# A change to a kernel

A Trainium2 kernel in raw Bass. Each change is traced through the code before it is run; then its result is given, and at the end why.

## The inputs

From the reference program:

~~~python
kernel_name = 'mk_gnn_ffn_d1_gnn_r16_7a6314'
~~~

The reference program's inputs, by name, type and shape:

~~~text
x: float32 [3125, 256]
src: int32 [103125]
dst: int32 [103125]
L0_gnn_W1: float32 [256, 256]
L0_gnn_b1: float32 [256]
L0_gnn_W2: float32 [256, 256]
L0_gnn_b2: float32 [256]
L0_gnn_prelu_a: float32 []
L0_ffn_gate_w: float32 [256, 8]
L0_ffn_gate_b: float32 [8]
L0_ffn_W1: float32 [8, 256, 512]
L0_ffn_b1: float32 [8, 512]
L0_ffn_W2: float32 [8, 512, 256]
L0_ffn_b2: float32 [8, 256]
~~~

## The kernel

This version passes the check below. Parts that the changes do not touch are left out, as marked.

~~~python
from contextlib import ExitStack
import concourse.bass as bass
from concourse import mybir
ALU = mybir.AluOpType
ACT = mybir.ActivationFunctionType
AX = mybir.AxisListType
F32 = mybir.dt.float32
F16 = mybir.dt.float16
I32 = mybir.dt.int32
U32 = mybir.dt.uint32
P = 128
GROUP = 5
STRIP_GROUPS = 25
CHUNK = 32
WINDOW = 256
SRC_BITS = 12
FEATURE_SCALE = 1024.0
HALF_TOP = 16384.0
LN_EPS = 1e-5
TOP = 2
class Tally:
    def __init__(self):
        self.n = 0
    def one(self):
        self.n += 1
        return 1
def gnn_moe_kernel(nc, x, src, dst, gW1, gb1, gW2, gb2, prelu_a, gate_w, gate_b, W1, b1, W2, b2, out):
    N, D = x.shape
    E = src.shape[0]
    NE, _, H = W1.shape
    NT = -(-N // P)
    TAIL = N - (NT - 1) * P
    NG = N // GROUP
    NS = NG // STRIP_GROUPS
    SROWS = GROUP * STRIP_GROUPS
    GC = GROUP * NT
    NPAD = NT * P
    FB = D // P
    HB = H // P
    CH_ROW = 26
    EROW = CH_ROW * CHUNK
    EPARTS = 125
    NCHUNK = CH_ROW * EPARTS
    EFULL = E // EROW
    EREST = E - EFULL * EROW
    assert N == NG * GROUP and NG == NS * STRIP_GROUPS and SROWS == 125 and EPARTS * EROW > E
    NO_EDGE = float(4095 * 4096)
    QUADS = [(q, min(4, STRIP_GROUPS - q)) for q in range(0, STRIP_GROUPS, 4)]
    TGROUPS = [(0, 7), (7, 6), (13, 6), (19, 6)]
    BLOCKS = [(b, 4) for b in range(0, NT - 5, 4)] + [(NT - 5, 3), (NT - 2, 2)]
    HALVES = [(0, 13), (13, NS)]
    CAP = NPAD
    ETILES = (TOP * N + NE * (P - 1)) // P
    with ExitStack() as ctx:
        def sb(name, shape, dt):
            return ctx.enter_context(nc.sbuf_tensor(name, shape, dt))
        def sig(name):
            return ctx.enter_context(nc.semaphore(name))
        word_dram = nc.dram_tensor("edge_words", [NCHUNK * CHUNK + WINDOW], F32, kind="Internal").ap()
        win_dram = nc.dram_tensor("windows", [NCHUNK, WINDOW], F32, kind="Internal").ap()
        shared_dram = nc.dram_tensor("counts_src_side_then_rows", [NE * CAP * 2 * D], F16, kind="Internal").ap()
        COUNTS = NS * P * NPAD
        srcside_dram = shared_dram[0:COUNTS].rearrange("(s p n) -> s p n", s=NS, p=P)
        sent_dram = shared_dram.rearrange("(r c) -> r c", c=2 * D)
        expert_out_dram = nc.dram_tensor("expert_rows", [ETILES * P, D], F32, kind="Internal").ap()
        dstside_dram = nc.dram_tensor("counts_dst_side", [NS, SROWS, NPAD], F16, kind="Internal").ap()
        xt = sb("xt", [P, NT, D], F32)
        EW = 2 * FB * H + 2 * HB * D
# ... lines 69 to 71 left out
        SPARE = NT * 2 * D + 4 * NPAD
        ef = sb("ef", [P, NS, 2 * D], F16)
        blocks = sb("blocks", [P, 3, 13, 512], F16)
        stT = sb("stT", [P, 2, FB, 512], F32)
# ... lines 76 to 90 left out
        work = sb("work", [P, 4, D], F32)
# ... lines 92 to 100 left out
        dinv = sb("dinv", [P, NT], F32)
# ... lines 102 to 107 left out
        gb1row = sb("gb1row", [P, D], F32)
        gb2row = sb("gb2row", [P, D], F32)
# ... lines 110 to 120 left out
        tri_h = sb("tri_h", [P, P], F16)
        ones_sq = sb("ones_sq", [P, P], F16)
# ... lines 123 to 136 left out
        runs = sb("runs", [P, NT + 1, NE], F32)
# ... lines 138 to 163 left out
        OH_RING = 4
        OHW = 4 * P * 2 // 2
        ohA, ohQ = [blk_f[:, k * OH_RING * OHW:(k + 1) * OH_RING * OHW].bitcast(F16).rearrange(
            "p (o g c r) -> p o g c r", o=OH_RING, g=4, r=2) for k in range(2)]
        CMP_RING, CMP_ROW = 20, NG + NG % 2
# ... lines 169 to 177 left out
        ZW = 896
# ... lines 179 to 194 left out
        EDGE_COLS = -(-NCHUNK * CHUNK // P)
        TRIO = 3
# ... lines 197 to 199 left out
        G_AT = 5 * EDGE_COLS
        G_OH = NT * SROWS + 1
# ... lines 202 to 209 left out
        ps = ctx.enter_context(nc.psum_tensor("ps", [P, 8, 512], F32))
        def bank_h(b):
            return ps[:, b, :].bitcast(F16)
# ... lines 213 to 231 left out
        s_p2, s_p2_out, s_wprod, s_post = [sig(n) for n in (
            "p2_half_summed", "p2_copied", "weight_product", "weight_product_read")]
# ... lines 234 to 244 left out
        s_ranked, s_ranks_out, s_places = sig("ranks_summed"), sig("ranks_read"), sig("places_made")
# ... lines 246 to 255 left out
        vstep = sig("vector_step")
        NQ = len(QUADS)
        NB = len(BLOCKS)
        TILES = [(b0, b0 + bn) for b0, bn in BLOCKS]
        QUAD_BANKS = (0, 1, 7)
        OUTS = [(a0, min(a0 + 6, NT - 1)) for a0 in range(0, NT - 1, 6)]
        COUNT_SCALE = 0.25
        G_BANKS = [(a, min(a + 4, NT)) for a in range(0, NT, 4)]
        G_LOOPS = EDGE_COLS // TRIO
# ... lines 265 to 277 left out
        G_END = clock
        def general_begins(e):
            e.wait_ge(s_quad, NS * NQ)
            e.wait_ge(s_turned_out, NS * len(TGROUPS))
            e.wait_ge(s_source_deg, NS)
            e.wait_ge(s_rest, NS)
            e.wait_ge(s_dinv, 1)
            e.wait_ge(s_rows_zeroed, 16)
            for b in range(2):
                e.wait_ge(s_src_stored[b], 16 * ((NS + 1 - b) // 2))
                e.wait_ge(s_dst_stored[b], 16 * ((NS + 1 - b) // 2))
        def general_pool(e):
            general_begins(e)
            e.iota(g_ohc.bitcast(I32)[:, 0:NT * SROWS], [[1, NT * SROWS]], base=1, channel_multiplier=0).then_inc(s_general, 1)
            e.wait_ge(s_general, G_END)
        def general_sync(e):
            general_begins(e)
            e.wait_ge(s_general, g_at["words"])
            e.dma_start(g_words, word_dram[0:P * EDGE_COLS].rearrange("(p m) -> p m", m=EDGE_COLS)).then_inc(s_general, 16)
            for s in range(NS):
                e.wait_ge(s_general, g_at[s, "store"])
                e.dma_start(srcside_dram[s], strips[:, 0, :]).then_inc(s_general, 16)
                e.wait_ge(s_general, g_at[s, "store_turned"])
                e.dma_start(dstside_dram[s], g_dst_side).then_inc(s_general, 16)
            e.wait_ge(s_general, G_END)
# ... lines 303 to 411 left out
        def unless_covered(e, general):
            e.wait_ge(s_flag, 1)
            flag = e.value_load(uncovered[0:1, 0:1], min_val=0, max_val=1)
            with e.If(flag):
                general(e)
        def sync_program(e):
# ... lines 418 to 465 left out
            e.wait_ge(s_out, 16 * (len(OUTS) + 1))
        def sync_blocks(e, layer):
            for bi, (b0, bn) in enumerate(BLOCKS):
                for hi, (s0, s1) in enumerate(HALVES):
                    h = (layer * NB + bi) * 2 + hi
                    if layer == 0:
                        for b in range(2):
                            e.wait_ge(s_dst_stored[b], 16 * ((s1 + 1 - b) // 2))
                    if h >= 3:
                        e.wait_ge(s_p2, h - 2)
                    e.dma_start(blocks[0:SROWS, h % 3, 0:s1 - s0, 0:bn * P],
                                dstside_dram.rearrange("s p n -> p s n")[:, s0:s1, b0 * P:(b0 + bn) * P]).then_inc(s_block[h % 3], 16)
        def pool_program(e):
            e.iota(iota_i[:, :], [[1, P]], base=0, channel_multiplier=0).then_inc(s_iota, 1)
# ... lines 480 to 488 left out
            for a in range(NT):
                e.wait_ge(s_hbuf, a + 1)
                e.wait_ge(s_feat_high, a + 1)
                e.tensor_tensor(feat[:, a, D:2 * D], hbuf[:, a % 4, :], feat[:, a, 0:D], ALU.subtract).then_inc(s_feat, 1)
            unless_covered(e, general_pool)
            e.wait_ge(s_stage_used, 2 * NE)
            for i in range(2):
                pool_stage(e, i)
            for bi in range(NB):
                if bi >= 1:
                    pool_finish(e, bi - 1)
                if bi >= 2:
                    pool_send(e, bi - 2)
                if bi >= 1:
                    pool_split(e, bi - 1)
            pool_finish(e, NB - 1)
            pool_send(e, NB - 2)
            pool_split(e, NB - 1)
            pool_send(e, NB - 1)
            e.wait_ge(s_row_ids, 1)
            e.wait_ge(s_p2, 4 * NB)
            for b in range(8):
                e.wait_ge(s_sent[b], 16 * TOP * len(range(b, NT, 8)))
            for t in range(ETILES):
                if t >= 4:
                    e.wait_ge(s_rows_turned, t - 3)
                e.indirect_dma_start(out=xg[:, t % 4, :], out_offset=None, in_=sent_dram,
# ... lines 516 to 527 left out
        def pool_stage(e, i):
            piece = (W2 if i % 2 else W1)[i // 2].rearrange("(b p) n -> p b n", p=P)
            e.dma_start(stage[:, i % 2, :].rearrange("p (b n) -> p b n", b=piece.shape[1]), piece).then_inc(s_restage[i % 2], 16)
        def pool_finish(e, bi):
            for a in range(*TILES[bi]):
                e.wait_ge(s_u, a + 1)
                e.tensor_tensor(xt[:, a, :], xt[:, a, :], work[:, a % 4, :], ALU.add).then_inc(s_x_added, 1)
            for a in range(*TILES[bi]):
                e.wait_ge(s_y_high, a + 1)
                e.tensor_tensor(yrow[:, a % 8, D:2 * D], ybuf[:, a % 4, :], yrow[:, a % 8, 0:D], ALU.subtract).then_inc(s_y_rest, 1)
        def pool_split(e, bi):
            n = 2 * H
            for i in range(3 * bi, min(3 * bi + 3, 2 * NE)):
                at = i * 2 * n
                e.wait_ge(s_stage_used, 2 * NE + 2 * i + 2)
                e.tensor_tensor(region[:, at + n:at + 2 * n], stage[:, i % 2, :], region[:, at:at + n], ALU.subtract).then_inc(s_parts, 1)
                if i + 2 < 2 * NE:
                    e.wait_ge(s_parts, i + 1)
                    pool_stage(e, i + 2)
        def pool_send(e, bi):
            e.wait_ge(s_rows_zeroed, 16)
            e.wait_ge(s_p1, 2 * NS)
            e.wait_ge(s_places, bi + 1)
            for a in range(*TILES[bi]):
                rows = P if a < NT - 1 else TAIL
                e.wait_ge(s_y_rest, a + 1)
                for c in range(TOP):
                    e.indirect_dma_start(out=sent_dram, out_offset=bass.IndirectOffsetOnAxis(ap=node_row_u[0:rows, a, c:c + 1], axis=0),
                                         in_=yrow[0:rows, a % 8, :], in_offset=None).then_inc(s_sent[a % 8], 16)
        def scalar_program(e):
# ... lines 558 to 562 left out
            e.dma_start(gb1c[:, :], gb1.rearrange("(b p) -> p b", p=P)).then_inc(s_weights, 16)
            e.dma_start(gb2row[:, :], gb2.partition_broadcast(P)).then_inc(s_weights, 16)
            e.dma_start(alpha[:, :], prelu_a.partition_broadcast(P)).then_inc(s_weights, 16)
            e.dma_start(gatew[:, :, :], gate_w.rearrange("(b p) n -> p b n", p=P)).then_inc(s_weights, 16)
# ... lines 567 to 605 left out
                e.activation(ef[0:SROWS, s, 0:D], ps[0:SROWS, 6 + s % 2, 0:D], ACT.Copy, scale=binv[0:SROWS, s:s + 1]).then_inc(s_high, 1)
            nb = NE * H // P
            e.wait_ge(s_feat, NT)
            e.dma_start(hbuf[:, 0, 0:nb], b1.rearrange("n h -> (n h)").rearrange("(p m) -> p m", p=P)).then_inc(s_b1, 16)
            e.wait_ge(s_b1, 16)
            e.activation(hbuf[:, 1, 0:nb], hbuf[:, 0, 0:nb], ACT.Square, accum_out=sumsq[:, 2 * NE:2 * NE + 1]).then_inc(s_b1_norm, 1)
            e.wait_ge(s_norms_summed, 1)
            e.activation(ssum[:, :], ps[:, 6, 0:3], ACT.Sqrt).then_inc(s_norm_roots, 1)
            for bi in range(NB):
                if bi >= 1:
                    scalar_finish(e, bi - 1)
                    scalar_columns(e, bi - 1)
                scalar_block(e, 1, bi)
                if bi >= 1:
                    scalar_gate(e, bi - 1)
            scalar_finish(e, NB - 1)
            scalar_columns(e, NB - 1)
            scalar_gate(e, NB - 1)
            e.wait_ge(s_p2, 4 * NB)
            e.dma_start(b2rows, b2.rearrange("n d -> (n d)").partition_broadcast(P)).then_inc(s_b2_rows, 16)
            for t in range(ETILES + 2):
                if t < ETILES:
                    b = t % 2
                    e.wait_ge(s_biased, t + 1)
# ... lines 630 to 636 left out
        def scalar_weight_norms(e):
            e.wait_ge(s_weights, 112)
            for b in range(FB):
                e.activation(work[:, b, :], gw1[:, b, :], ACT.Square, accum_out=nrm[:, b:b + 1]).then_inc(s_wnorm, 1)
            e.wait_ge(s_wnorm, FB)
            e.activation(nrm[:, :], nrm[:, :], ACT.Sqrt).then_inc(s_wnorm, 1)
        def scalar_turned(e, s, k):
            a0, an = TGROUPS[k]
            e.wait_ge(s_turned, len(TGROUPS) * s + k + 1)
            if s >= 2 and k == 0:
                e.wait_ge(s_dst_stored[s % 2], 16 * (s // 2))
                e.wait_ge(s_source_deg, s - 1)
                e.wait_ge(s_degj, s - 1)
            e.activation(strips[0:SROWS, 2 + s % 2, a0 * P:(a0 + an) * P], bank_h(2 + k % 2)[0:SROWS, 0:an * P], ACT.Copy,
                         accum_out=degj[0:SROWS, s % 2, k:k + 1]).then_inc(s_turned_out, 1)
        def scalar_high(e, s, bank):
            e.wait_ge(s_p1, s + 1)
            e.wait_ge(s_binv, s + 1)
            e.activation(ef[0:SROWS, s, 0:D], ps[0:SROWS, bank, 0:D], ACT.Copy, scale=binv[0:SROWS, s:s + 1]).then_inc(s_high, 1)
        def scalar_block(e, layer, bi):
            n = layer * NB + bi
            w = BLOCKS[bi][1] * P
            e.wait_ge(s_p2, 2 * (n + 1))
            if n >= 2:
                e.wait_ge(s_wprod, weights_through(n - 2))
            for fb in range(FB):
                e.activation(stT[:, n % 2, fb, 0:w], ps[:, 2 * (n % 2) + fb, 0:w], ACT.Copy).then_inc(s_p2_out, 1)
        def scalar_finish(e, bi):
            b0, b1_ = TILES[bi]
            for a in range(b0, b1_):
                if a < 4:
                    e.wait_ge(s_scales, 1)
                else:
                    e.wait_ge(s_y_turned, a - 3)
                    e.wait_ge(s_y_rest, a - 3)
                e.activation(ybuf[:, a % 4, :], xt[:, a, :], ACT.Identity, bias=nmr[:, a:a + 1], scale=rstd[:, a:a + 1]).then_inc(s_ynorm, 1)
            e.wait_ge(s_var2, bi + 1)
            e.activation(rstd[:, b0:b1_], mv[:, b0:b1_, 1], ACT.Sqrt, bias=epsc[:, 0:1]).then_inc(s_std2, 1)
            for a in range(b0, b1_):
                e.wait_ge(s_y, a + 1)
                if a >= 8:
                    e.wait_ge(s_sent[a % 8], 16 * TOP * (a // 8))
                e.activation(yrow[:, a % 8, 0:D], ybuf[:, a % 4, :], ACT.Copy).then_inc(s_y_high, 1)
        def scalar_columns(e, bi):
            for a in range(*TILES[bi]):
                e.wait_ge(s_y_turned, a + 1)
                if a >= 2:
                    e.wait_ge(s_logits, a - 1)
                e.activation(ycol[:, a % 2, :], ps[:, 6 + a % 2, 0:D], ACT.Copy).then_inc(s_ycol, 1)
        def scalar_gate(e, bi):
            bn = BLOCKS[bi][1]
            n = 2 * H
            e.wait_ge(s_shifted, bi + 1)
            e.activation(pr[:, 0:bn, :], pr[:, 0:bn, :], ACT.Exp).then_inc(s_exp, 1)
            for i in range(3 * bi, min(3 * bi + 3, 2 * NE)):
                at = i * 2 * n
                sc = sW2 if i % 2 else sW1
                e.wait_ge(s_restage[i % 2], 16 * (i // 2 + 1))
                e.wait_ge(s_scales, 1)
                e.activation(stage[:, i % 2, :], stage[:, i % 2, :], ACT.Copy, scale=sc[:, 0:1]).then_inc(s_stage_used, 1)
                e.wait_ge(s_stage_used, 2 * NE + 2 * i + 1)
                e.wait_ge(s_p1, 2 * NS)
                e.activation(region[:, at:at + n], stage[:, i % 2, :], ACT.Copy).then_inc(s_stage_used, 1)
        def weights_through(n):
            return (n // NB) * NT + TILES[n % NB][1]
# ... lines 702 to 766 left out
        def tensor_graph_weights(e):
            n = 0
            e.wait_ge(s_quad, 2 * NQ)
            for b in range(FB):
                e.wait_ge(s_wscaled, b + 1)
                if n:
                    e.wait_ge(s_wturned_out, n)
                e.matmul(ps[:, 7, 0:P], gb1b[:, :], ident_f[:, :], start=True, stop=True).then_inc(s_wturned, 1)
                n += 1
            for w in (gw1, gw2):
                for ob in range(FB):
                    for fb in range(FB):
                        e.wait_ge(s_wturned_out, n)
                        e.transpose(ps[:, 7, 0:P], w[:, ob, fb * P:(fb + 1) * P], ident_f[:, :]).then_inc(s_wturned, 1)
                        n += 1
            e.wait_ge(s_wturned_out, n)
            e.matmul(ps[:, 7, 0:1], ones_f[0:125, :], covered[0:125, 0:1], start=True, stop=True).then_inc(s_wturned, 1)
        def tensor_strip_part(e, s, k):
            counts = side[:, s % 2, :, 0:SROWS]
# ... lines 786 to 814 left out
        def tensor_second_product(e, layer, wT):
            e.wait_ge(s_rest, (layer + 1) * NS)
            for bi, (b0, bn) in enumerate(BLOCKS):
                n = layer * NB + bi
# ... lines 819 to 824 left out
                for hi, (s0, s1) in enumerate(HALVES):
                    h = n * 2 + hi
                    e.wait_ge(s_block[h % 3], 16 * (h // 3 + 1))
                    for s in range(s0, s1):
                        for fb in range(FB):
                            for part in range(2):
                                ins = e.matmul(ps[:, 2 * (n % 2) + fb, 0:w], ef[0:SROWS, s, part * D + fb * P:part * D + (fb + 1) * P],
                                               blocks[0:SROWS, h % 3, s - s0, 0:w], start=s == 0 and part == 0, stop=s == NS - 1 and part == 1)
                                if fb == FB - 1 and part == 1 and s == s1 - 1:
                                    ins.then_inc(s_p2, 1)
                        if s == 4 and bi >= 1:
                            tensor_weights(e, layer, bi - 1, wT)
                        if layer == 1:
                            if s == 9 and bi >= 2:
                                tensor_ranks(e, bi - 2)
                            if s == 19 and bi >= 1:
                                tensor_logits(e, bi - 1)
            tensor_weights(e, layer, NB - 1, wT)
            if layer == 1:
                tensor_ranks(e, NB - 2)
                tensor_logits(e, NB - 1)
                tensor_ranks(e, NB - 1)
        def tensor_weights(e, layer, bi, wT):
            n = layer * NB + bi
            e.wait_ge(s_p2_out, 2 * (n + 1))
            if n == 0:
                e.wait_ge(s_flag, 1)
            for k, a in enumerate(range(*TILES[bi])):
                t = layer * NT + a
                if t >= 2:
                    e.wait_ge(s_post, t - 1)
                for fb in range(FB):
                    ins = e.matmul(ps[:, 4 + t % 2, 0:D], stT[:, n % 2, fb, k * P:(k + 1) * P], wT[:, fb, :], start=fb == 0, stop=fb == FB - 1)
                ins.then_inc(s_wprod, 1)
        def tensor_logits(e, bi):
            b0, b1_ = TILES[bi]
            def product(a):
                e.wait_ge(s_ycol, a + 1)
                if a == 0:
                    e.wait_ge(s_gate_scaled, 1)
                for fb in range(FB):
                    ins = e.matmul(ps[:, 6 + a % 2, D:D + NE], ycol[:, a % 2, fb * P:(fb + 1) * P], gatew[:, fb, :], start=fb == 0, stop=fb == FB - 1)
                ins.then_inc(s_logits, 1)
            if bi >= 1:
                e.wait_ge(s_ranks_out, bi)
            for a in range(b0, b1_):
                if a - 2 >= b0:
                    product(a - 2)
                e.wait_ge(s_y, a + 1)
                if a >= 2:
                    e.wait_ge(s_logits_out, a - 1)
                else:
                    e.wait_ge(s_scales, 1)
                for fb in range(FB):
                    ins = e.transpose(ps[:, 6 + a % 2, fb * P:(fb + 1) * P], ybuf[:, a % 4, fb * P:(fb + 1) * P], ident_f[:, :])
                ins.then_inc(s_y_turned, 1)
            for a in range(max(b0, b1_ - 2), b1_):
                product(a)
        def tensor_ranks(e, bi):
            bank = 6 + bi % 2
            n = BLOCKS[bi][1] * NE
            ph = pick_h[:, 0:BLOCKS[bi][1], :].rearrange("p a k -> p (a k)")
            e.wait_ge(s_picked, bi + 1)
            e.wait_ge(s_logits_out, TILES[bi][1])
            e.matmul(ps[:, bank, 256:256 + n], tri_h[:, :], ph, start=True, stop=True)
            e.matmul(ps[:, bank, 320:320 + n], ones_sq[:, :], ph, start=True, stop=True).then_inc(s_ranked, 1)
        def tensor_experts(e):
            offset = {}
            def turn_rows(t):
                bank = bank_h(6)[:, (t % 2) * 2 * D:(t % 2 + 1) * 2 * D]
                e.wait_ge(s_rows[t % 4], 16 * (t // 4 + 1))
                if t >= 2:
                    e.wait_ge(s_rows_out, t - 1)
                for k in range(2 * FB):
                    ins = e.transpose(bank[:, k * P:(k + 1) * P], xg[:, t % 4, k * P:(k + 1) * P], ident_h[:, :])
                ins.then_inc(s_rows_turned, 1)
            def hidden(t):
                b = t % 2
                offset[t] = e.value_load(off_w[0:1, t:t + 1], min_val=0, max_val=(NE - 1) * EW)
                terms = [(xp, wp, fb) for xp, wp in ((0, 0), (0, 1), (1, 0)) for fb in range(FB)]
                e.wait_ge(s_rows_out, t + 1)
                if t >= 2:
                    e.wait_ge(s_biased, t - 1)
                for i, (xp, wp, fb) in enumerate(terms):
                    ins = e.matmul(ps[:, b, :], xcol[:, b, (xp * FB + fb) * P:(xp * FB + fb + 1) * P],
                                   region[:, bass.ds(offset[t] + (wp * FB + fb) * H, H)], start=i == 0, stop=i == len(terms) - 1)
                ins.then_inc(s_hidden, 1)
            def turn_hidden(t):
                b = t % 2
                e.wait_ge(s_gelu, t + 1)
                if t >= 2:
                    e.wait_ge(s_hidden_rest, t - 1)
                for hb in range(HB):
                    ins = e.transpose(ps[:, 2 + b, hb * P:(hb + 1) * P], hid[:, b, hb * P:(hb + 1) * P], ident_f[:, :])
                ins.then_inc(s_hidden_turned, 1)
            def result(t):
                b = t % 2
                terms = [(hp, wp, hb) for hp, wp in ((0, 0), (0, 1), (1, 0)) for hb in range(HB)]
                e.wait_ge(s_hidden_rest, t + 1)
                if t >= 2:
                    e.wait_ge(s_result_out, t - 1)
                for i, (hp, wp, hb) in enumerate(terms):
                    ins = e.matmul(ps[:, 4 + b, 0:D], hcol[:, b, hp, hb * P:(hb + 1) * P],
                                   region[:, bass.ds(offset[t] + 2 * FB * H + (wp * HB + hb) * D, D)], start=i == 0, stop=i == len(terms) - 1)
                ins.then_inc(s_result, 1)
            e.wait_ge(s_offsets, 1)
            turn_rows(0)
            e.wait_ge(s_parts, 2 * NE)
            e.wait_ge(s_p2_out, 4 * NB)
            for t in range(ETILES + 2):
                if t < ETILES:
                    hidden(t)
                if t + 1 < ETILES:
                    turn_rows(t + 1)
                if 1 <= t <= ETILES:
                    turn_hidden(t - 1)
                if t >= 2:
                    result(t - 2)
        def vector_program(e):
            v = Tally()
            def settle():
                e.wait_ge(vstep, v.n)
# ... lines 947 to 956 left out
            e.wait_ge(s_words, 1)
            e.tensor_reduce(cmax[0:EPARTS, :], word_f[0:EPARTS, :].rearrange("p (c k) -> p c k", k=CHUNK), AX.X, ALU.max).then_inc(vstep, v.one())
            settle()
            for c in range(CH_ROW):
# ... lines 961 to 1037 left out
            e.wait_ge(s_source_deg, NS)
            e.tensor_scalar(dinv[:, :], ps[:, 6, 0:NT], 1.0, None, ALU.max).then_inc(vstep, v.one())
            settle()
            e.reciprocal(dinv[:, :], dinv[:, :]).then_inc(s_dinv, 1)
            unless_covered(e, general_vector)
            e.wait_ge(s_dinv, 1)
            for a in range(NT):
                vector_first_layer(e, a, v, settle)
            for s in range(NS):
                vector_rest(e, s, NS + s, 6 + s % 2)
            vector_scales(e, v, settle)
            for bi in range(NB):
                if bi >= 1:
                    vector_second_layer(e, bi - 1, v, settle)
                if bi >= 2:
                    vector_places(e, bi - 2, v, settle)
                if bi >= 1:
                    vector_logits(e, bi - 1, v)
                    vector_gate(e, bi - 1, v, settle)
            vector_second_layer(e, NB - 1, v, settle)
            vector_places(e, NB - 2, v, settle)
            vector_logits(e, NB - 1, v)
            vector_gate(e, NB - 1, v, settle)
            vector_places(e, NB - 1, v, settle)
            vector_dispatch(e, v, settle)
            vector_experts(e)
            for a in range(NT):
                rows = P if a < NT - 1 else TAIL
# ... lines 1066 to 1074 left out
        def vector_codes(e, v, settle):
# ... lines 1076 to 1090 left out
            settle()
            e.tensor_scalar(code_f[0:125, :], code_f[0:125, :], -1.0, float(P - 1), ALU.max, ALU.min).then_inc(s_codes, 1)
            n = 0
            for dstT in (placeT, codeT):
# ... lines 1095 to 1101 left out
        def vector_covered(e, v, settle):
            e.wait_ge(s_codes, 2)
            for k, bound in enumerate((0.0, float(GC))):
                e.tensor_scalar(tile_i[0:125, :].bitcast(F32), code_f[0:125, :], bound, 0.0, ALU.is_ge, ALU.add,
                                accum_out=covered[0:125, k:k + 1]).then_inc(vstep, v.one())
                settle()
            e.tensor_tensor(covered[0:125, 0:1], covered[0:125, 0:1], covered[0:125, 1:2], ALU.subtract).then_inc(vstep, v.one())
        def vector_graph_weights(e, v, settle):
            e.wait_ge(s_weights, 112)
            e.scalar_tensor_tensor(out=amax[:, :], in0=alpha[:, :], scalar=-1.0, in1=alpha[:, :], op0=ALU.mult, op1=ALU.max).then_inc(vstep, v.one())
            settle()
            e.tensor_scalar(amax[:, :], amax[:, :], 1.0, None, ALU.max).then_inc(vstep, v.one())
            e.scalar_tensor_tensor(out=gb1s[:, :], in0=gb1c[:, :], scalar=-1.0, in1=gb1c[:, :], op0=ALU.mult, op1=ALU.max).then_inc(vstep, v.one())
            e.wait_ge(s_wnorm, FB + 1)
            settle()
# ... lines 1117 to 1119 left out
            settle()
            e.tensor_scalar(invs[:, :], invs[:, :], 1e-30, None, ALU.max).then_inc(vstep, v.one())
            settle()
            e.reciprocal(scl[:, :], invs[:, :]).then_inc(vstep, v.one())
# ... lines 1124 to 1129 left out
            for b in range(FB):
# ... lines 1131 to 1133 left out
                e.wait_ge(s_wturned, n + 1)
                e.tensor_copy(gb1row[:, b * P:(b + 1) * P], ps[:, 7, 0:P]).then_inc(s_wturned_out, 1)
                n += 1
            for wT in (gw1T, gw2T):
                for ob in range(FB):
                    for fb in range(FB):
                        e.wait_ge(s_wturned, n + 1)
                        if wT is gw1T:
                            e.tensor_copy(gw1T[:, fb, ob * P:(ob + 1) * P], ps[:, 7, 0:P]).then_inc(s_wturned_out, 1)
                        else:
                            e.tensor_scalar(gw2T[:, fb, ob * P:(ob + 1) * P], ps[:, 7, 0:P], invs[:, fb:fb + 1], None, ALU.mult).then_inc(s_wturned_out, 1)
                        n += 1
            e.wait_ge(s_wturned, n + 1)
            e.tensor_scalar(uncovered[:, :], ps[:, 7, 0:1], float(E), None, ALU.not_equal).then_inc(s_flag, 1)
        def vector_degrees(e, s, v, settle):
            inv = binv[0:SROWS, s:s + 1]
            e.wait_ge(s_turned_out, len(TGROUPS) * (s + 1))
            e.tensor_reduce(inv, degj[0:SROWS, s % 2, :], AX.X, ALU.add).then_inc(s_degj, 1)
            e.wait_ge(s_degj, s + 1)
            e.tensor_scalar(inv, inv, 1.0, None, ALU.max).then_inc(vstep, v.one())
            settle()
            e.reciprocal(inv, inv).then_inc(s_binv, 1)
        def vector_rest(e, s, n, bank):
            e.wait_ge(s_high, n + 1)
            e.scalar_tensor_tensor(out=ef[0:SROWS, s, D:2 * D], in0=ps[0:SROWS, bank, 0:D], scalar=binv[0:SROWS, s:s + 1], in1=ef[0:SROWS, s, 0:D],
                                   op0=ALU.mult, op1=ALU.subtract).then_inc(s_rest, 1)
        def vector_first_layer(e, a, v, settle):
            e.wait_ge(s_wprod, a + 1)
            e.scalar_tensor_tensor(out=work[:, 0, :], in0=ps[:, 4 + a % 2, 0:D], scalar=dinv[:, a:a + 1], in1=gb1row[:, :],
                                   op0=ALU.mult, op1=ALU.add).then_inc(s_post, 1)
            e.wait_ge(s_post, a + 1)
            e.tensor_scalar(work[:, 3, :], work[:, 0, :], 0.0, alpha[:, 0:1], ALU.min, ALU.mult).then_inc(vstep, v.one())
            settle()
            e.scalar_tensor_tensor(out=work[:, 1, :], in0=work[:, 0, :], scalar=0.0, in1=work[:, 3, :], op0=ALU.max, op1=ALU.add).then_inc(vstep, v.one())
            settle()
            e.tensor_copy(feat[:, a, 0:D], work[:, 1, :]).then_inc(vstep, v.one())
            settle()
            e.tensor_tensor(feat[:, a, D:2 * D], work[:, 1, :], feat[:, a, 0:D], ALU.subtract).then_inc(s_feat2, 1)
        def vector_scales(e, v, settle):
            e.wait_ge(s_stage_used, 2 * NE)
            e.tensor_reduce(ssum[:, 0:2], sumsq[:, 0:2 * NE].rearrange("p (n k) -> p k n", k=2), AX.X, ALU.add)
            e.wait_ge(s_b1_norm, 1)
            e.tensor_copy(ssum[:, 2:3], sumsq[:, 2 * NE:2 * NE + 1]).then_inc(s_norm_sums, 1)
            e.wait_ge(s_norm_roots, 1)
            e.tensor_scalar(ssum[:, :], ssum[:, :], 1e-15, None, ALU.max).then_inc(vstep, v.one())
            settle()
            e.scalar_tensor_tensor(out=ssum[:, 2:3], in0=ssum[:, 0:1], scalar=16.0, in1=ssum[:, 2:3], op0=ALU.mult, op1=ALU.add).then_inc(vstep, v.one())
            settle()
            e.tensor_scalar(ssum[:, 0:2], ssum[:, 0:2], 2.0 / HALF_TOP, None, ALU.mult).then_inc(vstep, v.one())
            e.tensor_scalar(ssum[:, 2:3], ssum[:, 2:3], 1.0 / HALF_TOP, None, ALU.mult).then_inc(vstep, v.one())
            settle()
            e.reciprocal(sW1[:, :], ssum[:, 0:1])
            e.reciprocal(sW2[:, :], ssum[:, 1:2])
            e.reciprocal(sH[:, :], ssum[:, 2:3])
            e.tensor_scalar(iW1[:, :], ssum[:, 0:1], 1.0 / FEATURE_SCALE, None, ALU.mult)
            e.tensor_tensor(iW2[:, :], ssum[:, 1:2], ssum[:, 2:3], ALU.mult).then_inc(s_scales, 1)
        def vector_second_layer(e, bi, v, settle):
            b0, b1_ = TILES[bi]
            tiles = range(b0, b1_)
            for a in tiles:
                e.wait_ge(s_wprod, NT + a + 1)
                if a >= 4:
                    e.wait_ge(s_x_added, a - 3)
                e.scalar_tensor_tensor(out=work[:, a % 4, :], in0=ps[:, 4 + (NT + a) % 2, 0:D], scalar=dinv[:, a:a + 1], in1=gb2row[:, :],
                                       op0=ALU.mult, op1=ALU.add).then_inc(s_post, 1)
            for a in tiles:
                e.wait_ge(s_post, NT + a + 1)
                e.wait_ge(s_ynorm, a + 1)
                ins = e.tensor_tensor(work[:, a % 4, :], work[:, a % 4, :], ybuf[:, a % 4, :], ALU.add)
                ins.then_inc(vstep, v.one())
            for a in tiles:
                settle()
                e.tensor_scalar(ybuf[:, a % 4, :], work[:, a % 4, :], 0.0, alpha[:, 0:1], ALU.min, ALU.mult).then_inc(vstep, v.one())
            for a in tiles:
                settle()
                e.scalar_tensor_tensor(out=work[:, a % 4, :], in0=work[:, a % 4, :], scalar=0.0, in1=ybuf[:, a % 4, :], op0=ALU.max, op1=ALU.add).then_inc(s_u, 1)
            for a in tiles:
                e.wait_ge(s_x_added, a + 1)
                e.bn_stats(bn6[:, a, :], xt[:, a, :]).then_inc(vstep, v.one())
            settle()
            for a in tiles:
                ins = e.bn_aggr(mv[:, a, :], bn6[:, a, :])
            ins.then_inc(s_var2, 1)
            e.wait_ge(s_std2, bi + 1)
            e.reciprocal(rstd[:, b0:b1_], rstd[:, b0:b1_]).then_inc(vstep, v.one())
            settle()
            e.tensor_scalar(rstd[:, b0:b1_], rstd[:, b0:b1_], FEATURE_SCALE, None, ALU.mult).then_inc(vstep, v.one())
            settle()
            for a in tiles:
                e.tensor_scalar(ybuf[:, a % 4, :], xt[:, a, :], mv[:, a, 0:1], rstd[:, a:a + 1], ALU.subtract, ALU.mult).then_inc(s_y, 1)
        def vector_logits(e, bi, v):
            b0, b1_ = TILES[bi]
            for a in range(b0, b1_):
                e.wait_ge(s_logits, a + 1)
                e.tensor_copy(logit_acc[:, a - b0, :], ps[:, 6 + a % 2, D:D + NE]).then_inc(s_logits_out, 1)
        def vector_gate(e, bi, v, settle):
            b0, bn = BLOCKS[bi]
            shp3, shp4 = [P, bn, NE], [P, bn, NE, NE]
            p3, c3, r3, l3 = pr[:, 0:bn, :], cw[:, 0:bn, :], rank[:, 0:bn, :], place[:, 0:bn, :]
            ca, cb = cmp_a[:, 0:bn], cmp_b[:, 0:bn]
            per_node = rd[:, 0:bn].rearrange("p (a o) -> p a o", o=1).broadcast_to(shp3)
            low = lower[:, :, :].rearrange("p (o k) n -> p o k n", o=1).broadcast_to(shp4)
            e.wait_ge(s_logits_out, b0 + bn)
            e.tensor_tensor(p3, logit_acc[:, 0:bn, :], gatebr[:, :].rearrange("p (o k) -> p o k", o=1).broadcast_to(shp3), ALU.add).then_inc(vstep, v.one())
            settle()
            e.tensor_reduce(rd[:, 0:bn], p3, AX.X, ALU.max).then_inc(vstep, v.one())
            settle()
            e.tensor_tensor(p3, p3, per_node, ALU.subtract).then_inc(s_shifted, 1)
            e.wait_ge(s_exp, bi + 1)
            e.tensor_reduce(rd[:, 0:bn], p3, AX.X, ALU.add).then_inc(vstep, v.one())
            settle()
            e.reciprocal(rd[:, 0:bn], rd[:, 0:bn]).then_inc(vstep, v.one())
            settle()
            e.tensor_tensor(p3, p3, per_node, ALU.mult).then_inc(vstep, v.one())
            mine = p3.rearrange("p a (k o) -> p a k o", o=1).broadcast_to(shp4)
            other = p3.rearrange("p a (o k) -> p a o k", o=1).broadcast_to(shp4)
            settle()
            e.tensor_tensor(ca, other, mine, ALU.is_equal).then_inc(vstep, v.one())
            settle()
            e.tensor_tensor(ca, ca, low, ALU.mult).then_inc(vstep, v.one())
            e.tensor_tensor(cb, other, mine, ALU.is_gt).then_inc(vstep, v.one())
            settle()
            e.tensor_tensor(ca, ca, cb, ALU.add).then_inc(vstep, v.one())
            settle()
            e.tensor_reduce(r3, ca, AX.X, ALU.add).then_inc(vstep, v.one())
            settle()
            e.tensor_scalar(r3, r3, float(TOP), None, ALU.is_lt).then_inc(vstep, v.one())
            settle()
            if b0 + bn == NT:
                e.tensor_scalar(rank[:, bn - 1, :], rank[:, bn - 1, :], valid[:, 0:1], None, ALU.mult).then_inc(vstep, v.one())
                settle()
            if bi >= 1:
                e.wait_ge(s_ranked, bi)
            e.tensor_copy(pick_h[:, 0:bn, :], r3).then_inc(s_picked, 1)
            e.tensor_tensor(c3, p3, r3, ALU.mult)
            e.tensor_tensor(ca, r3.rearrange("p a (o k) -> p a o k", o=1).broadcast_to(shp4), low, ALU.mult).then_inc(vstep, v.one())
            settle()
            e.tensor_reduce(l3, ca, AX.X, ALU.add).then_inc(vstep, v.one())
            settle()
            e.tensor_tensor(pick[:, b0:b0 + bn, 1, :], l3, r3, ALU.mult).then_inc(vstep, v.one())
            settle()
            e.tensor_tensor(pick[:, b0:b0 + bn, 0, :], r3, pick[:, b0:b0 + bn, 1, :], ALU.subtract).then_inc(vstep, v.one())
        def vector_places(e, bi, v, settle):
            b0, bn = BLOCKS[bi]
            bank = 6 + bi % 2
            c3, l3, cb = cw[:, 0:bn, :], place[:, 0:bn, :], cmp_b[:, 0:bn]
            shp3 = [P, bn, NE]
            n = bn * NE
            e.wait_ge(s_ranked, bi + 1)
            for k in range(bn):
                settle()
                e.tensor_tensor(runs[:, b0 + k + 1, :], ps[:, bank, 320 + k * NE:320 + (k + 1) * NE], runs[:, b0 + k, :], ALU.add).then_inc(vstep, v.one())
            settle()
            e.tensor_tensor(l3, ps[:, bank, 256:256 + n].rearrange("p (a k) -> p a k", k=NE), runs[:, b0:b0 + bn, :], ALU.add).then_inc(s_ranks_out, 1)
            e.wait_ge(s_ranks_out, bi + 1)
            e.tensor_tensor(l3, l3, e_row[:, :].rearrange("p (o k) -> p o k", o=1).broadcast_to(shp3), ALU.add).then_inc(vstep, v.one())
            for c in range(TOP):
                for values, to in ((l3, node_row), (c3, wgt)):
                    settle()
                    e.tensor_tensor(cb[:, :, 0, :], pick[:, b0:b0 + bn, c, :], values, ALU.mult).then_inc(vstep, v.one())
                    settle()
                    e.tensor_reduce(to[:, b0:b0 + bn, c], cb[:, :, 0, :], AX.X, ALU.add).then_inc(vstep, v.one())
            settle()
            e.tensor_copy(node_row_u[:, b0:b0 + bn, :], node_row[:, b0:b0 + bn, :]).then_inc(s_places, 1)
        def vector_dispatch(e, v, settle):
            def along(ap, n):
                return ap.rearrange("p (o k) -> p o k", o=1).broadcast_to([P, n, NE])
            e.wait_ge(s_places, NB)
            settle()
            e.tensor_scalar(tiles_f[:, :], runs[:, NT, :], float(P - 1), None, ALU.add).then_inc(vstep, v.one())
            settle()
            e.tensor_copy(tiles_i[:, :], tiles_f[:, :]).then_inc(vstep, v.one())
# ... lines 1306 to 1323 left out
            e.tensor_reduce(tile_b[:, :], tile_cmp[:, 1], AX.X, ALU.add).then_inc(vstep, v.one())
            e.tensor_scalar(tile_e[:, :], tile_e[:, :], float(NE - 1), None, ALU.min).then_inc(vstep, v.one())
            settle()
            e.tensor_scalar(off_w[:, :], tile_e[:, :], float(EW), None, ALU.mult)
# ... lines 1328 to 1333 left out
            settle()
            e.tensor_scalar(tile_b[:, :], tile_b[:, :], float(NE * CAP - P), part_f[:, 0:1], ALU.min, ALU.add).then_inc(vstep, v.one())
            settle()
            e.tensor_copy(row_u[:, :], tile_b[:, :]).then_inc(s_row_ids, 1)
# ... lines 1338 to 1349 left out
        def vector_experts(e):
            offset = {}
            def columns(t):
                bank = bank_h(6)[:, (t % 2) * 2 * D:(t % 2 + 1) * 2 * D]
                e.wait_ge(s_rows_turned, t + 1)
                if t >= 2:
                    e.wait_ge(s_hidden, t - 1)
                e.tensor_copy(xcol[:, t % 2, :], bank).then_inc(s_rows_out, 1)
            def biased(t):
                b = t % 2
                offset[t] = e.value_load(off_b[0:1, t:t + 1], min_val=0, max_val=(NE - 1) * D)
                e.wait_ge(s_hidden, t + 1)
                if t == 0:
                    e.wait_ge(s_b1_rows, 16)
                if t >= 2:
                    e.wait_ge(s_hidden_turned, t - 1)
                e.scalar_tensor_tensor(out=hid[:, b, :], in0=ps[:, b, :], scalar=iW1[:, 0:1], in1=b1rows[:, bass.ds(offset[t] * (H // D), H)],
                                       op0=ALU.mult, op1=ALU.add).then_inc(s_biased, 1)
            def rest(t):
                b = t % 2
                e.wait_ge(s_hidden_high, t + 1)
                e.scalar_tensor_tensor(out=hcol[:, b, 1, :], in0=ps[:, 2 + b, :], scalar=sH[:, 0:1], in1=hcol[:, b, 0, :],
                                       op0=ALU.mult, op1=ALU.subtract).then_inc(s_hidden_rest, 1)
            def result(t):
                e.wait_ge(s_result, t + 1)
                if t == 0:
                    e.wait_ge(s_b2_rows, 16)
                if t >= 4:
                    e.wait_ge(s_expert_stored[t % 4], 16 * (t // 4))
                e.scalar_tensor_tensor(out=yo[:, t % 4, :], in0=ps[:, 4 + t % 2, 0:D], scalar=iW2[:, 0:1], in1=b2rows[:, bass.ds(offset[t], D)],
                                       op0=ALU.mult, op1=ALU.add).then_inc(s_result_out, 1)
# ... lines 1381 to 1394 left out
        def _(e):
            tensor_program(e)
        @block.scalar
        def _(e):
            scalar_program(e)
        @block.vector
        def _(e):
            vector_program(e)
        @block.gpsimd
        def _(e):
            pool_program(e)
        @block.sync
        def _(e):
            sync_program(e)
_INS = ["x", "src", "dst", "L0_gnn_W1", "L0_gnn_b1", "L0_gnn_W2", "L0_gnn_b2", "L0_gnn_prelu_a", "L0_ffn_gate_w",
        "L0_ffn_gate_b", "L0_ffn_W1", "L0_ffn_b1", "L0_ffn_W2", "L0_ffn_b2"]
def kernel(**inputs):
# ... lines 1412 to 1416 left out
    for name in _INS:
# ... lines 1418 to 1420 left out
        args.append(nc.dram_tensor(name, a.shape, mybir.dt.from_np(a.dtype), kind="ExternalInput").ap())
    out = nc.dram_tensor("out", arrays["x"].shape, F32, kind="ExternalOutput").ap()
# ... lines 1423 to 1426 left out
~~~

## The check

Each version is built for the chip and then run in the instruction-level simulator with its race detector on. The run must end, and the outputs must be finite and agree with the reference within bounds. A version can fail by a data race, a semaphore race, a deadlock, NaN or inf, wrong values, a read of memory that it has not written, or a refusal by the build. The simulator fills memory that was never written with NaN and refuses most reads of bytes that still belong to an earlier tile.

## Change 1, to the kernel above

~~~diff
--- before.py
+++ after.py
@@ -499,10 +499,10 @@
                     pool_finish(e, bi - 1)
                 if bi >= 2:
                     pool_send(e, bi - 2)
-                if bi >= 1:
-                    pool_split(e, bi - 1)
+                    pool_split(e, bi - 2)
             pool_finish(e, NB - 1)
             pool_send(e, NB - 2)
+            pool_split(e, NB - 2)
             pool_split(e, NB - 1)
             pool_send(e, NB - 1)
             e.wait_ge(s_row_ids, 1)
@@ -612,12 +612,14 @@
             e.wait_ge(s_norms_summed, 1)
             e.activation(ssum[:, :], ps[:, 6, 0:3], ACT.Sqrt).then_inc(s_norm_roots, 1)
             for bi in range(NB):
+                if bi >= 2:
+                    scalar_columns(e, bi - 2)
+                    scalar_gate(e, bi - 2)
                 if bi >= 1:
                     scalar_finish(e, bi - 1)
-                    scalar_columns(e, bi - 1)
                 scalar_block(e, 1, bi)
-                if bi >= 1:
-                    scalar_gate(e, bi - 1)
+            scalar_columns(e, NB - 2)
+            scalar_gate(e, NB - 2)
             scalar_finish(e, NB - 1)
             scalar_columns(e, NB - 1)
             scalar_gate(e, NB - 1)
@@ -832,18 +834,21 @@
                                                blocks[0:SROWS, h % 3, s - s0, 0:w], start=s == 0 and part == 0, stop=s == NS - 1 and part == 1)
                                 if fb == FB - 1 and part == 1 and s == s1 - 1:
                                     ins.then_inc(s_p2, 1)
+                        if layer == 1 and s == 2 and bi >= 2:
+                            tensor_logits(e, bi - 2)
                         if s == 4 and bi >= 1:
                             tensor_weights(e, layer, bi - 1, wT)
-                        if layer == 1:
-                            if s == 9 and bi >= 2:
-                                tensor_ranks(e, bi - 2)
-                            if s == 19 and bi >= 1:
-                                tensor_logits(e, bi - 1)
+                        if layer == 1 and s == 17 and bi >= 2:
+                            tensor_ranks(e, bi - 2)
+            if layer == 1:
+                tensor_logits(e, NB - 2)
             tensor_weights(e, layer, NB - 1, wT)
             if layer == 1:
                 tensor_ranks(e, NB - 2)
                 tensor_logits(e, NB - 1)
                 tensor_ranks(e, NB - 1)
+        def weight_slot(t):
+            return ps[:, 4 + t % 4 // 2, t % 2 * D:(t % 2 + 1) * D]
         def tensor_weights(e, layer, bi, wT):
             n = layer * NB + bi
             e.wait_ge(s_p2_out, 2 * (n + 1))
@@ -851,10 +856,10 @@
                 e.wait_ge(s_flag, 1)
             for k, a in enumerate(range(*TILES[bi])):
                 t = layer * NT + a
-                if t >= 2:
-                    e.wait_ge(s_post, t - 1)
+                if t >= 4:
+                    e.wait_ge(s_post, t - 3)
                 for fb in range(FB):
-                    ins = e.matmul(ps[:, 4 + t % 2, 0:D], stT[:, n % 2, fb, k * P:(k + 1) * P], wT[:, fb, :], start=fb == 0, stop=fb == FB - 1)
+                    ins = e.matmul(weight_slot(t), stT[:, n % 2, fb, k * P:(k + 1) * P], wT[:, fb, :], start=fb == 0, stop=fb == FB - 1)
                 ins.then_inc(s_wprod, 1)
         def tensor_logits(e, bi):
             b0, b1_ = TILES[bi]
@@ -865,8 +870,6 @@
                 for fb in range(FB):
                     ins = e.matmul(ps[:, 6 + a % 2, D:D + NE], ycol[:, a % 2, fb * P:(fb + 1) * P], gatew[:, fb, :], start=fb == 0, stop=fb == FB - 1)
                 ins.then_inc(s_logits, 1)
-            if bi >= 1:
-                e.wait_ge(s_ranks_out, bi)
             for a in range(b0, b1_):
                 if a - 2 >= b0:
                     product(a - 2)
@@ -886,8 +889,8 @@
             ph = pick_h[:, 0:BLOCKS[bi][1], :].rearrange("p a k -> p (a k)")
             e.wait_ge(s_picked, bi + 1)
             e.wait_ge(s_logits_out, TILES[bi][1])
-            e.matmul(ps[:, bank, 256:256 + n], tri_h[:, :], ph, start=True, stop=True)
-            e.matmul(ps[:, bank, 320:320 + n], ones_sq[:, :], ph, start=True, stop=True).then_inc(s_ranked, 1)
+            e.matmul(ps[:, bank, 288:288 + n], tri_h[:, :], ph, start=True, stop=True)
+            e.matmul(ps[:, bank, 352:352 + n], ones_sq[:, :], ph, start=True, stop=True).then_inc(s_ranked, 1)
         def tensor_experts(e):
             offset = {}
             def turn_rows(t):
@@ -1047,13 +1050,15 @@
                 vector_rest(e, s, NS + s, 6 + s % 2)
             vector_scales(e, v, settle)
             for bi in range(NB):
+                if bi >= 2:
+                    vector_logits(e, bi - 2, v)
+                    vector_gate(e, bi - 2, v, settle)
                 if bi >= 1:
                     vector_second_layer(e, bi - 1, v, settle)
                 if bi >= 2:
                     vector_places(e, bi - 2, v, settle)
-                if bi >= 1:
-                    vector_logits(e, bi - 1, v)
-                    vector_gate(e, bi - 1, v, settle)
+            vector_logits(e, NB - 2, v)
+            vector_gate(e, NB - 2, v, settle)
             vector_second_layer(e, NB - 1, v, settle)
             vector_places(e, NB - 2, v, settle)
             vector_logits(e, NB - 1, v)
@@ -1159,7 +1164,7 @@
                                    op0=ALU.mult, op1=ALU.subtract).then_inc(s_rest, 1)
         def vector_first_layer(e, a, v, settle):
             e.wait_ge(s_wprod, a + 1)
-            e.scalar_tensor_tensor(out=work[:, 0, :], in0=ps[:, 4 + a % 2, 0:D], scalar=dinv[:, a:a + 1], in1=gb1row[:, :],
+            e.scalar_tensor_tensor(out=work[:, 0, :], in0=weight_slot(a), scalar=dinv[:, a:a + 1], in1=gb1row[:, :],
                                    op0=ALU.mult, op1=ALU.add).then_inc(s_post, 1)
             e.wait_ge(s_post, a + 1)
             e.tensor_scalar(work[:, 3, :], work[:, 0, :], 0.0, alpha[:, 0:1], ALU.min, ALU.mult).then_inc(vstep, v.one())
@@ -1194,7 +1199,7 @@
                 e.wait_ge(s_wprod, NT + a + 1)
                 if a >= 4:
                     e.wait_ge(s_x_added, a - 3)
-                e.scalar_tensor_tensor(out=work[:, a % 4, :], in0=ps[:, 4 + (NT + a) % 2, 0:D], scalar=dinv[:, a:a + 1], in1=gb2row[:, :],
+                e.scalar_tensor_tensor(out=work[:, a % 4, :], in0=weight_slot(NT + a), scalar=dinv[:, a:a + 1], in1=gb2row[:, :],
                                        op0=ALU.mult, op1=ALU.add).then_inc(s_post, 1)
             for a in tiles:
                 e.wait_ge(s_post, NT + a + 1)
@@ -1282,9 +1287,9 @@
             e.wait_ge(s_ranked, bi + 1)
             for k in range(bn):
                 settle()
-                e.tensor_tensor(runs[:, b0 + k + 1, :], ps[:, bank, 320 + k * NE:320 + (k + 1) * NE], runs[:, b0 + k, :], ALU.add).then_inc(vstep, v.one())
-            settle()
-            e.tensor_tensor(l3, ps[:, bank, 256:256 + n].rearrange("p (a k) -> p a k", k=NE), runs[:, b0:b0 + bn, :], ALU.add).then_inc(s_ranks_out, 1)
+                e.tensor_tensor(runs[:, b0 + k + 1, :], ps[:, bank, 352 + k * NE:352 + (k + 1) * NE], runs[:, b0 + k, :], ALU.add).then_inc(vstep, v.one())
+            settle()
+            e.tensor_tensor(l3, ps[:, bank, 288:288 + n].rearrange("p (a k) -> p a k", k=NE), runs[:, b0:b0 + bn, :], ALU.add).then_inc(s_ranks_out, 1)
             e.wait_ge(s_ranks_out, bi + 1)
             e.tensor_tensor(l3, l3, e_row[:, :].rearrange("p (o k) -> p o k", o=1).broadcast_to(shp3), ALU.add).then_inc(vstep, v.one())
             for c in range(TOP):
~~~

### Trace

Step 1. The hunks, in order.
- Pool loop: `pool_split(e, bi - 2)` replaces `pool_split(e, bi - 1)`. `pool_split(e, NB - 2)` is added to the tail. Touches `stage`, `region`, `s_parts`, `s_restage`.
- Scalar loop: `scalar_columns`/`scalar_gate` of bi-2 now come before `scalar_finish(bi - 1)`, with a tail for NB-2.
- Tensor loop: `tensor_logits(bi - 2)` at s == 2, weights at s == 4, `tensor_ranks(bi - 2)` at s == 17, and `tensor_logits(NB - 2)` after the loop.
- `weight_slot(t)`: four slots in banks 4 and 5, two per bank. The wait becomes `s_post >= t - 3`.
- `tensor_logits` drops `wait_ge(s_ranks_out, bi)`.
- Rank columns move from 256/320 to 288/352 in banks 6 and 7, for the matmuls and for `vector_places`.
- Vector loop: logits and gate of bi-2 come before second layer bi-1. Vector reads of the weight product use `weight_slot`.

Step 2. Constants. TGROUPS end at 25 tiles, so NT = 25; SROWS = 125, and HALVES with s == 19 in use agree with NS = 25. BLOCKS = 0-4, 4-8, 8-12, 12-16, 16-20, 20-23, 23-25, so NB = 7. TOP = 2 picks among experts, so NE is at least 2 and 2*NE at least 4.

Step 3. `weight_slot` bytes. t = 0: bank 4, cols 0:D. t = 1: bank 4, D:2D. t = 2, 3: bank 5. t = 4 returns to bank 4, 0:D, and waits `s_post >= 1`, so tile 0 has been read. t = 25 (layer 1, a = 0) has 25 % 4 = 1, bank 4, D:2D, last used by t = 21, and it waits `s_post >= 22`. Last, t = 49 waits 46, which covers t = 45. Both sides use t = NT + a. The bytes are safe. `start` on t = 1 clears the bank's bits, but group 0 is complete by then, so no sum is lost.

Step 4. Is the bank itself safe? For t = 1 the tensor queue has no wait on `s_post`, while Vector reads slot 0 of the same bank as soon as `s_wprod` is 1. Before, t = 1 went to bank 5. The Trainium skill's PSUM page says that a TensorE write and a VectorE read on one bank and quadrant together raise a collision even at disjoint columns. This is a real fault on the chip. Whether the simulator's detector counts disjoint columns in one bank is not shown. Open as a possible B.

Step 5. Rank columns. The product of tile a writes D:D+NE, and ranks use 288:288+n and 352:352+n, n at most 4*NE. With D = 256 and NE = 8 these are 256:264, 288:320 and 352:384, disjoint. The dropped `s_ranks_out` wait leaves bytes untouched, because transposes write 0:D. Ranks of bi-2 are issued at s == 17 and `tensor_logits(bi - 1)` follows at s == 2 of the next block. A transpose may share the bank with Vector's rank read, which is the same bank question as step 4.

Step 6. Vector and tensor order at block 2. Tensor at s == 2 runs logits(0): transposes of tiles 0 and 1 need `s_y` 1 and 2, from `vector_second_layer(0)` in trip 1. Its inputs are weights(0) at block 1 s == 4, `s_ynorm` from `scalar_finish(0)` in scalar trip 1, and `s_x_added` from `pool_finish(0)` in pool trip 1. All come. For a = 2, product(0) needs `s_ycol` 1 from `scalar_columns(0)`, the first call of scalar trip 2, and the transposes of tile 2 after it need `s_logits_out` 1 from `vector_logits(0)`, the first of vector trip 2. Logits(0) completes.

Step 7. Gate(0). Vector increments `s_shifted` and waits `s_exp >= 1`. Scalar's `scalar_gate(0)` does the Exp first, so Vector goes on through gate(0) to `vector_second_layer(1)`. Scalar is now in the weight loop `for i in range(3 * bi, min(3 * bi + 3, 2 * NE))`, i = 0, 1, 2.

Step 8. Who feeds that loop? `e.wait_ge(s_restage[i % 2], 16 * (i // 2 + 1))`: i = 0 needs s_restage[0] >= 16 and i = 1 needs s_restage[1] >= 16, both from the two `pool_stage` calls before the pool loop. i = 2 needs s_restage[0] >= 32. The second 16 comes from `pool_stage(e, 2)`, issued in `pool_split(0)` after the i = 0 subtraction. The printed lines have no other increment of `s_restage`, and the thresholds 16, 16, 32 leave no room for one.

Step 9. When does Pool reach `pool_split(0)`? Pool trip 1 now holds only `pool_finish(0)`. Trip 2 runs `pool_finish(1)`, then `pool_send(0)`, then `pool_split(0)`. `pool_finish(1)` begins with `e.wait_ge(s_u, 5)` for a = 4.

Step 10. Who raises `s_u` to 5? `vector_second_layer(1)`. Its first loop needs `s_wprod >= 30` for a = 4 (weights(1) at block 2 s == 4, after logits(0)) and `s_x_added >= 1`, both available. Its second loop has `e.wait_ge(s_ynorm, a + 1)`, so `s_ynorm >= 5`. That increment is in `scalar_finish(1)`, which now stands after `scalar_gate(0)` in scalar trip 2.

Step 11. The cycle: Scalar in gate(0) at i = 2 waits for s_restage[0] = 32. Pool cannot issue that load until `pool_finish(1)` sees `s_u` = 5. Vector cannot raise `s_u` until `s_ynorm` = 5. Scalar raises `s_ynorm` only after gate(0). Each engine issues its stream in order, so nothing steps around it. In the earlier order, Pool trip 1 ran finish(0) then split(0), which needed only tiles 0 to 3, already normalised by Scalar before gate(0). The cycle is new.

Step 12. Does some count avoid it? i = 2 exists whenever 2*NE >= 3, which holds. `pool_send(0)` before the split also needs `s_places >= 1` from `vector_places(0)`, which follows second layer 1: a second arc of the same cycle. Timing cannot change this.

Step 13. The tail: `pool_finish(NB - 1)` precedes split(NB-2), while `scalar_gate(NB - 2)` precedes `scalar_finish(NB - 1)`. The gate range for bi = 5 starts at i = 15, so at 2*NE = 16 only i = 15 remains there; the hang in trip 2 comes first anyway.

Step 14. Weighing. The cycle of steps 8 to 11 is certain on every schedule, and the omitted lines of these programs lie outside it. The shared-bank access of step 4 comes earlier in time, but it counts only if the detector works by bank rather than by bytes. The forecast is a hang in layer 1, at block 2, with Scalar, Pool and Vector waiting on each other.

Verdict before the run: it deadlocks (chance of passing: 3 in 100).

### Result

The version failed with a data race.

~~~text
PsumBankConflict: PSUM bank conflict (core 0): DVE READ(ps) and the earlier PE WRITE(ps) both use PSUM bank 4, partitions 0-31, and nothing orders them: the earlier instruction is PE instruction #4035 and engine DVE is only synchronized with PE instructions through #4033.
Prior Instruction I-8614 :  PE Matmult out=[dt.float32@ps_set+2304:[[4096, 128], [1, 256]]] in=[dt.float32@gw1T_set+256:[[512, 128], [1, 256]], dt.float32@stT_set+640:[[2048, 128], [1, 128]]] start_tensor_calc=False stop_tensor_calc=True tile_size=(128, 128) tile_position=(0, 0)  update:S[weight_product]++1
Current Instruction I-23195 : DVE TensorScalarPtr wait:S[weight_product]>=1 out=[dt.float32@work_set:[[1024, 128], [1, 256]]] in=[dt.float32@ps_set+2048:[[4096, 128], [1, 256]], dt.float32@dinv_set:[[25, 128], [1, 1]], dt.float32@gb1row_set:[[256, 128], [1, 256]]] op0=AluOpType.mult reverse0=False op1=AluOpType.add reverse1=False apply_transpose=False is_tensor_scalar_addr=False is_scalar_tensor_tensor=True is_tensor_tensor_scan=False negate_second_output=False  update:S[weight_product_read]++1
~~~

## Trying a fix

Step 4 found it: DVE reads tile 0 at `ps_set+2048` on `weight_product` >= 1, reaching PE #4033, while #4035 writes tile 1 at +2304, bank 4. Whole blocks must alternate between engines. Mended too: step 5's unguarded rank reads and step 11's cycle, through Pool's order.

~~~diff
--- before.py
+++ after.py
@@ -496,12 +496,13 @@
                 pool_stage(e, i)
             for bi in range(NB):
+                if bi >= 2:
+                    pool_split(e, bi - 2)
                 if bi >= 1:
                     pool_finish(e, bi - 1)
                 if bi >= 2:
                     pool_send(e, bi - 2)
-                    pool_split(e, bi - 2)
+            pool_split(e, NB - 2)
             pool_finish(e, NB - 1)
             pool_send(e, NB - 2)
-            pool_split(e, NB - 2)
             pool_split(e, NB - 1)
             pool_send(e, NB - 1)
@@ -857,6 +858,6 @@
             for k, a in enumerate(range(*TILES[bi])):
                 t = layer * NT + a
-                if t >= 4:
-                    e.wait_ge(s_post, t - 3)
+                if k == 0 and t > 0:
+                    e.wait_ge(s_post, t)
                 for fb in range(FB):
                     ins = e.matmul(weight_slot(t), stT[:, n % 2, fb, k * P:(k + 1) * P], wT[:, fb, :], start=fb == 0, stop=fb == FB - 1)
@@ -871,4 +872,6 @@
                     ins = e.matmul(ps[:, 6 + a % 2, D:D + NE], ycol[:, a % 2, fb * P:(fb + 1) * P], gatew[:, fb, :], start=fb == 0, stop=fb == FB - 1)
                 ins.then_inc(s_logits, 1)
+            if bi >= 1:
+                e.wait_ge(s_ranks_out, bi)
             for a in range(b0, b1_):
                 if a - 2 >= b0:
@@ -1164,5 +1167,5 @@
                                    op0=ALU.mult, op1=ALU.subtract).then_inc(s_rest, 1)
         def vector_first_layer(e, a, v, settle):
-            e.wait_ge(s_wprod, a + 1)
+            e.wait_ge(s_wprod, next(end for start, end in TILES if a < end))
             e.scalar_tensor_tensor(out=work[:, 0, :], in0=weight_slot(a), scalar=dinv[:, a:a + 1], in1=gb1row[:, :],
                                    op0=ALU.mult, op1=ALU.add).then_inc(s_post, 1)
@@ -1197,5 +1200,5 @@
             tiles = range(b0, b1_)
             for a in tiles:
-                e.wait_ge(s_wprod, NT + a + 1)
+                e.wait_ge(s_wprod, NT + b1_)
                 if a >= 4:
                     e.wait_ge(s_x_added, a - 3)
~~~

At most four consecutive tiles form a block, so their slots differ. Vector reads none before the block's last product, and TensorE starts the next block only after every read. Restored `s_ranks_out` orders banks 6 and 7. Splitting before `pool_finish(bi - 1)` needs only gate work that Scalar performs before its matching finish. The new waits point backwards in each stream. Left-out buffer aliases or waits tied to the moved calls remain the main risk. Chance of passing: 85 in 100.

The patched version passed the check.

The run confirms that the patched version passes, in the simulator and not on a chip. The patch cures the conflict but adds more order than needed. "Whole blocks must alternate between engines" is false: order per bank would do. Reading tile 0 also waits for tiles 2 and 3 in bank 5, which gives up overlap of products and reads inside a block. No run tested the Pool order or the `s_ranks_out` wait alone.

## Why change 1 failed

The deciding rule is that a bank is shared whatever the columns. It stands in the message and in the Trainium skill's PSUM page, which measured `PSUM_COLLISION` with wrong data at disjoint columns, so overlap would harm a chip too. Before the change, tile t had bank `4 + t % 2`, so neighbours lay in different banks, and `s_post >= t - 1` guarded reuse.

The trace in hindsight. Step 4 found the exact pair, then left it "Open as a possible B", and step 14 said that it counts "only if the detector works by bank rather than by bytes". The PSUM page counts by bank and quadrant, and the run shows the check reporting disjoint columns of one bank. The doubt should not have ranked this pair below the hang. The access lies in layer 0, before any layer 1 code of these programs, and its missing order holds on every schedule, so it ranks first.

Step 5 also stopped too soon. The first two transposes of `tensor_logits` of block bi-1 wait for `s_y`, which `vector_second_layer` raises before `vector_places(bi - 2)` reads the rank bank, and for `s_logits_out` counts that `vector_logits(bi - 2)` has already reached. Without `wait_ge(s_ranks_out, bi)` that is likely a second bank conflict (not run); the patched version restores the wait.

The cycle of steps 7 to 11 holds in the printed code (not run, as the conflict came first). The patched version lacks it: `pool_split(e, bi - 2)` now precedes `pool_finish(e, bi - 1)`, and the tail is reordered likewise.

To carry over. When a change packs two PSUM tiles into one bank, check that any two accesses by different engines to the same bank and quadrant are ordered one way or the other, even at disjoint columns. Rank such an unordered pair by where it stands in the program against any later hang.
